# A change to a kernel

A Trainium2 kernel in raw Bass. Each change is traced through the code before it is run; then its result is given, and at the end why.

## The inputs

From the reference program:

~~~python
kernel_name = 'mk_lm_tower_d1_tok_ids1024_r4_4b7766'
~~~

The reference program's inputs, by name, type and shape:

~~~text
x: int32 [2, 2048]
L0_tok_emb_table: float32 [50257, 256]
L0_attn_Wqkv: float32 [256, 768]
L0_attn_bqkv: float32 [768]
L0_attn_Wout: float32 [256, 256]
L0_attn_bout: float32 [256]
L0_ffn_Wg: float32 [256, 8]
L0_ffn_bg: float32 [8]
L0_ffn_W1: float32 [8, 256, 1024]
L0_ffn_b1: float32 [8, 1024]
L0_ffn_W2: float32 [8, 1024, 256]
L0_ffn_b2: float32 [8, 256]
~~~

## The kernel

This version passes the check below. Parts that the changes do not touch are left out, as marked.

~~~python
from contextlib import ExitStack
import concourse.bass as bass
from concourse import mybir
F32 = mybir.dt.float32
F16 = mybir.dt.float16
BF16 = mybir.dt.bfloat16
I32 = mybir.dt.int32
U32 = mybir.dt.uint32
ALU = mybir.AluOpType
ACT = mybir.ActivationFunctionType
AX_X = mybir.AxisListType.X
P = 128
B, S, D = 2, 2048, 256
TOKENS = B * S
TILES = TOKENS // P
NB = S // P
DC = D // P
H, DH = 16, 16
PAIRS = H // 2
VW = DH + 1
E, F = 8, 1024
FC = F // P
TOPK = 2
GROUP = 4
GROUPS = TILES // GROUP
GT = GROUP * P
BLOCKS = B * (NB + 2)
PADDED = BLOCKS * P
REGION = TOKENS + P
SLOTS = TOPK * TOKENS // P + E - 1
SLOTS_RUN = SLOTS + SLOTS % 2
# ... lines 32 to 35 left out
HS = 16.0
YS = HS * WS
# ... lines 38 to 56 stand in the diff
        def sem(name):
            return top.enter_context(nc.semaphore(name))
        psum = top.enter_context(nc.psum_tensor("psum", [P, 8, 512], F32))
        psum16 = psum[:].bitcast(F16)
        w1_16 = keep("w1_16", [P, E * DC * 2 * F], F16)
        w2_16 = keep("w2_16", [P, E * FC * 2 * D], F16)
        b1_col = keep("b1_col", [P, E * FC], F32)
        wo16 = keep("wo16", [P, DC, 2, D], F16)
        wg16 = keep("wg16", [P, DC, 2, E], F16)
        bias3 = keep("bias3", [3, D + E], BF16)
        ones3 = keep("ones3", [3, P], BF16)
        ident16 = keep("ident16", [P, P], F16)
        ident32 = keep("ident32", [P, P], F32)
        before = keep("before", [P, P], BF16)
        ones_sq = keep("ones_sq", [P, P], BF16)
# ... lines 72 to 80 stand in the diff
            def sb(name, shape, dt):
                return ph.enter_context(nc.sbuf_tensor(name, shape, dt))
            idx_all = sb("idx_all", [P, TILES], I32)
            idx_col = sb("idx_col", [P, 2, GROUP], I32)
            h_t = sb("h_t", [P, 2, GROUP, D], F32)
            pe_xs = sb("pe_xs", [P, 2, GROUP, D], F32)
            x16 = sb("x16", [P, GROUP, 2, D], F16)
# ... lines 88 to 104 left out
            s_small = sem("small_loaded")
# ... lines 106 to 111 left out
            s_idx = sem("index_column_copied")
# ... lines 113 to 118 left out
            s_tr = sem("x_transposed")
# ... lines 120 to 155 left out
            def _(sp):
# ... lines 157 to 161 left out
                def load_weights(e, rows):
                    for r in rows:
# ... lines 164 to 167 left out
                        else:
                            src = w2[bass.ds(e * F + (r - 2) * 4 * P, 4 * P), :].rearrange("(c p) n -> p c n", p=P)
# ... lines 170 to 175 left out
                def step(i, r):
# ... lines 177 to 181 left out
                    for m in range(4):
                        sp.wait_ge(s_qk_lo, g * 4 + m + 1)
                        for part in range(3):
                            lo = (part == 2) if m < 2 else (part == 1)
                            if m < 2:
                                dst = q_stack[m % 2, part * P:(part + 1) * P, bass.ds(g * GT, GT)]
                            else:
                                dst = k_stack[m % 2, part * P:(part + 1) * P, bass.ds(g * GT + P + (g // (NB // GROUP)) * 2 * P, GT)]
# ... lines 190 to 201 left out
                sp.dma_start(own_weights[2][1], wout.rearrange("(c p) n -> p c n", p=P)).then_inc(s_w_in[2], 16)
                sp.dma_start(own_weights[3][1], wg.rearrange("(c p) n -> p c n", p=P)).then_inc(s_w_in[3], 16)
# ... lines 204 to 215 stand in the diff
                    for u in range(GROUP):
                        sp.wait_ge(s_h_out[r][u], GROUPS // 2 * 16)
            @block.gpsimd
            def _(pool):
                g_ = nc.gpsimd
                def gather(i, r, u):
                    t = (i * 2 + r) * GROUP + u
                    wait(pool, s_emb[r][u], i * 16)
                    g_.tensor_copy(idx_col[:, r, u:u + 1], idx_all[:, bass.ds(t, 1)]).then_inc(s_idx, 1)
# ... lines 225 to 365 left out
            def _(pe):
                def transpose(i, r):
                    g = i * 2 + r
                    wait(pe, s_xT, g * 2)
                    for u in range(GROUP):
                        pe.wait_ge(s_lo, g * GROUP + u + 1)
                        for c in range(2 * DC):
                            at = ((u % 2) * 4 + c) * P
                            last = nc.tensor.transpose(psum16[:, u // 2, at:at + P],
                                                       x16[:, u, c // DC, (c % DC) * P:(c % DC + 1) * P], ident16[:])
                        if u % 2:
                            last.then_inc(s_tr, 1)
# ... lines 378 to 403 left out
                transpose(0, 0)
# ... lines 405 to 433 stand in the diff
        self.k_stack = k_stack
        self.mask_tab = mask_tab
        self.minus_half = minus_half
        self.nc = nc
        self.ones3 = ones3
# ... lines 439 to 462 stand in the diff
        nonlocal n
        if last:
            ins.then_inc(done, 1)
            return
        ins.then_inc(step, 1)
        n += 1
        dve.wait_ge(step, n)
# ... lines 470 to 474 left out
    then(v_.scalar_tensor_tensor(out=out3, in0=tmp, scalar=sel[:, 1:2], in1=out3, op0=ALU.mult, op1=ALU.add))
    then(v_.tensor_tensor(row, row, tmp, ALU.subtract))
    then(v_.tensor_copy(tmp, row))
    then(v_.scalar_tensor_tensor(out=out3, in0=tmp, scalar=sel[:, 2:3], in1=out3, op0=ALU.mult, op1=ALU.add), last=True)
def held(eng, s_passed, *waits):
# ... lines 480 to 485 stand in the diff
def turns(eng, count, turn):
    turn(0)
    with eng.Fori(1, count) as i:
        turn(i)
ROUTE_STEPS = 16
def attend(k):
    nc, sem, psum, psum16 = k.nc, k.sem, k.psum, k.psum16
    ident16, ident32, bias3, ones3 = k.ident16, k.ident32, k.bias3, k.ones3
    with ExitStack() as ph:
        def sb(name, shape, dt):
            return ph.enter_context(nc.sbuf_tensor(name, shape, dt))
        RING = 4
# ... lines 498 to 501 left out
        hh = sb("hh", [P, 2, D], F32)
# ... lines 503 to 509 left out
        a16 = sb("a16", [P, 2, D], F16)
        stat = sb("stat2", [P, 6], F32)
# ... lines 512 to 518 stand in the diff
        gi = sb("gi", [P, 8], U32)
        member = sb("member", [P, E], BF16)
        pos_t = sb("pos_t", [P, RING, TOPK], I32)
# ... lines 522 to 533 left out
        s_h2 = sem("h2_added")
        s_h2o = sem("h2_stored")
        s_ln = sem("ln2_steps")
        s_var, s_rstd = sem("ln2_variance"), sem("ln2_inv_std")
        s_xhi, s_xlo = sem("x2_hi"), sem("x2_lo")
        s_xtr, s_x2T, s_gate = sem("x2_transposed"), sem("x2T_copied"), sem("gate_logits")
        s_gm, s_ge = sem("gate_max_negated"), sem("gate_exp")
        s_rt = sem("route_steps")
# ... lines 542 to 547 stand in the diff
        def over_tiles(eng, step, peeled=1):
# ... lines 549 to 560 left out
        def _(sp):
# ... lines 562 to 577 left out
            def load_values(i, u):
# ... lines 579 to 582 left out
                sp.dma_start(vs[:, r, :, :, :].rearrange("p j h w -> p j (h w)"),
                             k.v_rows[bass.ds(at, 3 * P), :].rearrange("(j p) n -> p j n", p=P)).then_inc(s_vl[r], 16)
            def load_residual(i, u):
                t = i * RING + u
                r = u % 2
                wait(sp, s_h2o, (t - 1) * 16)
                sp.dma_start(hh[:, r, :], k.h1_rows[bass.ds(t * P, P), :]).then_inc(s_h1[r], 16)
# ... lines 590 to 593 left out
                             mT[:]).then_inc(s_mrow[u], 16)
# ... lines 595 to 601 stand in the diff
                if known(t, 3):
                    load(*ahead(i, u, 3))
                    load_mask(*ahead(i, u, 3))
# ... lines 605 to 619 left out
            sp.wait_ge(s_h2o, TILES * 16)
        @block.gpsimd
        def _(pool):
            g_ = nc.gpsimd
            g_.memset(ks[:].rearrange("p r q t -> p (r q t)").bitcast(F32), 0.0).then_inc(s_zero, 1)
            def inv_std(t):
# ... lines 626 to 634 stand in the diff
                    held(pool, k.s_passed, (s_exp, t * PAIRS + p + 1))
                    pr = probs[:, p % 4, :, :, :]
                    g_.affine_select(out=pr[:, 0, :, :], in_=pr[:, 0, :, :], compare_op=ALU.is_ge, fill=0.0, base=0,
                                     pattern=[[0, 2], [-1, P]], channel_multiplier=1).then_inc(s_sel, 1)
                    g_.affine_select(out=pr[:, 2, :, :], in_=pr[:, 2, :, :], compare_op=ALU.is_ge, fill=0.0, base=0,
                                     pattern=[[0, 2], [1, P]], channel_multiplier=-1).then_inc(s_sel, 1)
                    if p == 2 and known(t, -2):
                        inv_std(t - 2)
                    if p in (4, 6) and known(t, -4):
                        scatter(*ahead(i, u, -4), t - 4, (p // 2 - 2,))
            over_tiles(pool, body)
            last = TILES // RING - 1
            inv_std(TILES - 2)
            scatter(last, 0, TILES - 4)
            inv_std(TILES - 1)
            for u in range(1, RING):
                scatter(last, u, TILES - RING + u)
            for u in range(RING):
                pool.wait_ge(s_sc1[u], TILES // RING * TOPK * 16)
        @block.scalar
        def _(act):
            a_ = nc.scalar
            def out_copy(t):
                wait(act, s_pv, t * PAIRS + PAIRS)
                wait(act, s_alo, t)
                a_.copy(oT[:], psum[:, 6, :]).then_inc(s_oT, 1)
            def att_hi(t):
                wait(act, s_att, t + 1)
                wait(act, s_atr, t)
                a_.copy(a16[:, 0, :], att).then_inc(s_ahi, 1)
# ... lines 665 to 671 stand in the diff
            def x_copy(t):
                wait(act, s_xtr, t + 1)
                a_.copy(actT[:].rearrange("p c t -> p (c t)"), psum16[:, 7, 0:4 * P]).then_inc(s_x2T, 1)
            def gate_exp(t):
                wait(act, s_gm, t + 1)
                wait(act, s_rt, t * ROUTE_STEPS)
                a_.activation(g8[:, 1, :], psum[:, 7, 0:E], ACT.Exp, bias=gs[:, 0:1], scale=1.0 / PS,
                              accum_out=gs[:, 1:2]).then_inc(s_ge, 1)
# ... lines 680 to 711 left out
        def _(dve):
# ... lines 713 to 745 left out
            def statistics(u, t, n):
                if n == 0:
                    wait(dve, s_h2, t + 1)
                    v_.bn_stats(stat[:], hh[:, u % 2, :]).then_inc(s_ln, 1)
# ... lines 750 to 752 left out
                if n == 2:
                    wait(dve, s_ln, t * 3 + 2)
                    v_.tensor_scalar(rstd[:, 0:1], mv[:, 1:2], EPS, XS ** -2, ALU.add, ALU.mult).then_inc(s_var, 1)
            def norm2(u, t):
                wait(dve, s_rstd, t + 1)
                wait(dve, s_xlo, t)
# ... lines 759 to 772 stand in the diff
                    wait(dve, s_ge, t + 1)
                    v_.reciprocal(gs[:, 2:3], gs[:, 1:2]).then_inc(s_rt, 1)
                if n == 1:
                    made(0)
                    v_.tensor_scalar(g8[:, 2, :], g8[:, 1, :], gs[:, 2:3], None, ALU.mult).then_inc(s_rt, 1)
                if n == 2:
                    held(dve, k.s_passed, (s_rt, t * ROUTE_STEPS + 2 + 1))
                    v_.max(g8[:, 3, :], g8[:, 2, :]).then_inc(s_rt, 1)
# ... lines 781 to 787 left out
                if n == 5:
                    made(3)
                    v_.tensor_copy(g8[:, 4, :], gi[:]).then_inc(s_rt, 1)
                if n == 6:
                    made(4)
                    v_.reciprocal(gs[:, 4:5], gs[:, 3:4]).then_inc(s_rt, 1)
                if n == 7:
                    made(5)
                    v_.tensor_scalar(g8[:, 5, :], k.iota_e[:], g8[:, 4, 0:1], None, ALU.is_equal).then_inc(s_rt, 1)
                if n == 8:
                    made(5)
# ... lines 799 to 813 stand in the diff
                    wait(dve, s_pos, t)
                    v_.tensor_tensor(g8[:, 7, :], psum[:, 7, 16:16 + E], k.base[:, r, :], ALU.add).then_inc(s_rt, 1)
                if n == 1:
                    v_.tensor_tensor(k.base[:, 1 - r, :], psum[:, 7, 16 + E:16 + 2 * E], k.base[:, r, :], ALU.add).then_inc(s_rt, 1)
                if n in (2, 3):
                    made(0)
                    c = n - 2
# ... lines 821 to 829 stand in the diff
            for t in range(2):
# ... lines 831 to 834 left out
            def step(i, u, t):
# ... lines 836 to 838 left out
                for s in range(H):
                    if known(t, 2):
                        maxima(*ahead(i, u, 2), t + 2, s)
                    if known(t, -2):
                        at = ahead(i, u, -2)
                        if s == 1:
                            residual(*at, t - 2)
# ... lines 846 to 852 stand in the diff
                            norm2(at[1], t - 2)
                        if s == 12:
                            x_lo(at[1], t - 2)
                    if known(t, -3):
                        if s == 8:
# ... lines 858 to 872 stand in the diff
                residual(last, u, t)
# ... lines 874 to 885 stand in the diff
            x_lo(RING - 2, TILES - 2)
# ... lines 887 to 898 left out
        def _(pe):
# ... lines 900 to 949 left out
            def project(t):
                wait(pe, s_aT, t + 1)
                three_pass(psum[:, 7, 0:D], actT, k.wo16, ones3[:, 0:P], bias3[:, KEPT_OUT:KEPT_OUT + D]).then_inc(s_wo, 1)
# ... lines 953 to 961 stand in the diff
                three_pass(psum[:, 7, 0:E], actT, k.wg16, ones3[:, 0:P], bias3[:, KEPT_G:KEPT_G + E]).then_inc(s_gate, 1)
            def projection_read(t):
                wait(pe, s_h2, min(t + 1, TILES) if isinstance(t, int) else t + 1)
            def rank(t):
# ... lines 966 to 968 left out
                nc.tensor.matmul(psum[:, 7, 16 + E:16 + 2 * E], k.ones_sq[:], member[:], start=True, stop=True).then_inc(s_rank, 1)
# ... lines 970 to 1014 left out
            for u in (RING - 2, RING - 1):
# ... lines 1016 to 1022 stand in the diff
    def then(ins):
        ins.then_inc(s_step, 1)
        step[0] += 1
        dve.wait_ge(s_step, step[0])
# ... lines 1027 to 1035 stand in the diff
    then(v_.tensor_copy(si[:, 0, :], up))
    then(v_.tensor_scalar(si[:, 1, :], si[:, 0, :], P.bit_length() - 1, None, ALU.arith_shift_right))
    then(v_.tensor_copy(tiles, si[:, 1, :]))
# ... lines 1039 to 1061 stand in the diff
        def sb(name, shape, dt):
# ... lines 1063 to 1092 stand in the diff
    nc, sem, psum, psum16 = k.nc, k.sem, k.psum, k.psum16
# ... lines 1094 to 1100 stand in the diff
        y = sb("y", [P, 2, D], F32)
        b2_all = sb("b2_all", [P, E * D], F32)
        s_b2 = sem("b2_loaded")
        s_x = [sem(f"rows_loaded{u}") for u in range(2)]
        s_tr = [sem(f"rows_transposed{u}") for u in range(2)]
        s_xT = [sem(f"rows_T_copied{u}") for u in range(2)]
        s_h = [sem(f"hidden_made{u}") for u in range(2)]
# ... lines 1108 to 1115 stand in the diff
            return eng.value_load(k.slot_tab[0:1, which, bass.ds(s, 1)], min_val=0, max_val=top)
        @block.sync
        def _(sp):
            sp.dma_start(b2_all[:], k.b2.to_broadcast([P, E * D])).then_inc(s_b2, 16)
# ... lines 1120 to 1134 stand in the diff
        @block.scalar
        def _(act):
            def turn(i):
                for u in range(2):
                    e = entry(act, 0, i * 2 + u)
                    wait(act, s_lo[u], i * 2)
                    for f in range(FC):
                        wait(act, s_h[u], i * 2 + f // 4 + 1)
                        nc.scalar.activation(gel[:, u, f, :], psum[:, 2 + 2 * u + f // 4, (f % 4) * P:(f % 4 + 1) * P],
                                             ACT.Gelu_apprx_tanh, bias=k.b1_col[:, bass.ds(e * FC + f, 1)],
                                             scale=1.0 / PS).then_inc(s_g[u], 1)
            turns(act, SLOTS_RUN // 2, turn)
        @block.vector
        def _(dve):
            v_ = nc.vector
            def y_copy(i, u):
                dve.wait_ge(s_y[u], i + 1)
# ... lines 1152 to 1158 stand in the diff
                    dve.wait_ge(s_g[u], i * FC + half * 4 + 4)
                    if half == 0:
                        wait(dve, s_y[u], i)
                    v_.tensor_scalar(h16[:, u, 0, c, :], gel[:, u, c, :], HS, None, ALU.mult).then_inc(s_hi[u], 1)
                    dve.wait_ge(s_hi[u], i * 2 + half + 1)
                    v_.scalar_tensor_tensor(out=h16[:, u, 1, c, :], in0=gel[:, u, c, :], scalar=HS, in1=h16[:, u, 0, c, :],
                                            op0=ALU.mult, op1=ALU.subtract).then_inc(s_lo[u], 1)
            def x_copy(i, u):
                dve.wait_ge(s_tr[u], i + 1)
                wait(dve, s_h[u], i * 2)
                v_.tensor_copy(xT[:, u, :, :].rearrange("p c t -> p (c t)"), psum16[:, u, 0:4 * P]).then_inc(s_xT[u], 1)
            dve.wait_ge(s_b2, 16)
            x_copy(0, 0)
            def step(i, u, first, last):
# ... lines 1173 to 1178 stand in the diff
            step(0, 1, False, False)
            with dve.Fori(1, SLOTS_RUN // 2 - 1) as i:
                step(i, 0, False, False)
                step(i, 1, False, False)
            step(SLOTS_RUN // 2 - 1, 0, False, False)
            step(SLOTS_RUN // 2 - 1, 1, False, True)
            y_copy(SLOTS_RUN // 2 - 1, 1)
        @block.tensor
        def _(pe):
            def transpose(i, u):
# ... lines 1189 to 1195 stand in the diff
                wait(pe, s_g[u], i * FC)
                for f in range(FC):
                    ps = psum[:, 2 + 2 * u + f // 4, (f % 4) * P:(f % 4 + 1) * P]
# ... lines 1199 to 1224 left out
            with pe.Fori(1, SLOTS_RUN // 2 - 1) as i:
                step(i, 0, False, False)
                step(i, 1, False, False)
# ... lines 1228 to 1295 stand in the diff
    inv = np.power(10000.0, (np.float32(-2.0) * i / np.float32(D)).astype(np.float64)).astype(np.float32)
    ang = pos[:, None] * inv[None, :]
    table = np.stack([np.sin(ang.astype(np.float64)), np.cos(ang.astype(np.float64))], axis=-1)
    return np.tile(table.reshape(S, D).astype(np.float32), (B, 1))
def window_masks(np):
# ... lines 1301 to 1305 left out
    return np.tile(np.where(inside, 0, NEG_BITS).reshape(NB * P, 3 * P).astype(np.uint16), (B, 1))
def kernel(x, L0_tok_emb_table, L0_attn_Wqkv, L0_attn_bqkv, L0_attn_Wout, L0_attn_bout, L0_ffn_Wg, L0_ffn_bg,
# ... lines 1308 to 1317 left out
    row = np.concatenate([lay(bqkv)[0], np.asarray(L0_attn_bout), np.asarray(L0_ffn_bg)])
# ... lines 1319 to 1321 left out
    arrays = {
# ... lines 1323 to 1333 left out
        "part_sel": np.eye(3, dtype=np.float32),
        "mask_tab": window_masks(np),
        "valid_row": np.tile(valid.reshape(1, 1, -1), (1, PAIRS, 1)),
        "iota8": np.tile(np.arange(E, dtype=np.float32), (P, 1)),
# ... lines 1338 to 1348 stand in the diff
~~~

## The check

Each version is built for the chip and then run in the instruction-level simulator with its race detector on. The run must end, and the outputs must be finite and agree with the reference within bounds. A version can fail by a data race, a semaphore race, a deadlock, NaN or inf, wrong values, a read of memory that it has not written, or a refusal by the build. The simulator fills memory that was never written with NaN and refuses most reads of bytes that still belong to an earlier tile. The race detector takes semaphore waits and drains, with what follows from them, as order. Queue order serves between TensorE's matmuls and transposes, except in the row-tile case below; on another engine it does not order a compute instruction's write after an earlier compute instruction's read, whatever the distance. It also counts as data races, when nothing orders them, two engines on one PSUM bank and 32-partition quadrant, reads included; two matmuls from different row tiles of one tiling mode into one bank and quadrant; and two Pool instructions in which different Q7 cores both read or both write the same 16 partitions, the cores being counted from each operand's start partition. A wait on an engine's compute instruction covers its earlier compute instructions. Most reads of SBUF or PSUM bytes last written under another tensor's name are refused, padding included.

## Change 1, to the kernel above

~~~diff
--- before.py
+++ after.py
@@ -38,19 +38,19 @@
 SCALE = 1.0 / D ** 0.5
 NEG_BITS = 0xF149
 ONES_ROW = 112
+XW = D + 4
+TOKEN, WEIGHTS, FIRST = D, D + 1, D + 3
 OB_QKV, OB_OUT, OB_G, OB_2 = 0, 3 * D, 4 * D, 4 * D + E
 KEPT_OUT, KEPT_G = 0, D
 WROWS = 4
 def build(nc, x_idx, emb, pe_tab, wqkv, wout, wg, w1, b1, w2, b2, biases, part_sel,
-          mask_tab, valid_row, iota8, slot_iota, region_base, part_col, out):
+          mask_tab, valid_row, iota8, slot_iota, region_base, part_col, token_of, out):
     dram = lambda n, s, d: nc.dram_tensor(n, s, d, kind="Internal").ap()
     q_stack = dram("q_stack", (2, 3 * P, TOKENS), F16)
     k_stack = dram("k_stack", (2, 3 * P, PADDED), F16)
     v_rows = dram("v_rows", (PADDED, H * VW), F32)
     h1_rows = dram("h1_rows", (TOKENS, D), F32)
-    h2_rows = dram("h2_rows", (TOKENS, D), F32)
-    x_lists = dram("x_lists", (E * REGION, 2 * D), F16)
-    y_slots = dram("y_slots", (SLOTS_RUN * P, D), F32)
+    x_lists = dram("x_lists", (E * REGION, XW), I32)
     with ExitStack() as top:
         def keep(name, shape, dt):
             return top.enter_context(nc.sbuf_tensor(name, shape, dt))
@@ -72,9 +72,8 @@
         minus_half = keep("minus_half", [P, 1], F32)
         iota_e = keep("iota_e", [P, E], F32)
         base = keep("base", [P, 2, E], F32)
-        pos_all = keep("pos_all", [P, TILES * TOPK], F32)
-        y_pos = keep("y_pos", [P, TILES * TOPK], I32)
-        w_all = keep("w_all", [P, TILES * TOPK], F32)
+        token_no = keep("token_no", [P, TILES], I32)
+        slot_expert = keep("slot_expert", [P, SLOTS_RUN], F32)
         slot_tab = keep("slot_tab", [1, 2, SLOTS_RUN], I32)
         s_passed = sem("waits_passed")
         with ExitStack() as ph:
@@ -204,12 +203,13 @@
                 sp.dma_start(sel[:], part_sel).then_inc(s_bias_in, 16)
                 sp.dma_start(brow[:], biases).then_inc(s_bias_in, 16)
                 load_positions(0, 1)
-                for dst, src in ((iota_e[:], iota8), (base[:, 0, :], region_base), (b1_col[:], b1)):
+                for dst, src in ((iota_e[:], iota8), (base[:, 0, :], region_base), (b1_col[:], b1),
+                                 (token_no[:], token_of)):
                     sp.dma_start(dst, src).then_inc(s_small, 16)
                 store_h(0, 0)
                 load_weights(0, range(WROWS))
                 group_turns(sp, step)
-                sp.wait_ge(s_small, 3 * 16)
+                sp.wait_ge(s_small, 4 * 16)
                 sp.wait_ge(s_qk_out, GROUPS * 12 * 16)
                 sp.wait_ge(s_v_out, GROUPS * 16)
                 for r in two:
@@ -405,29 +405,27 @@
                 pe.wait_ge(s_w_lo, WROWS)
                 pe.wait_ge(s_bias, 2)
                 group_turns(pe, step)
-        shared = Shared(b1_col=b1_col, b2=b2, base=base, before=before, bias3=bias3,
-                        h1_rows=h1_rows, h2_rows=h2_rows, ident16=ident16, ident32=ident32, iota_e=iota_e,
-                        k_stack=k_stack, mask_tab=mask_tab, minus_half=minus_half, nc=nc, ones3=ones3,
-                        ones_sq=ones_sq, out=out, part_col=part_col, pos_all=pos_all, psum=psum,
-                        psum16=psum16, q_stack=q_stack, s_passed=s_passed, sem=sem, slot_iota=slot_iota,
-                        slot_tab=slot_tab, v_rows=v_rows, valid_row=valid_row, w1_16=w1_16, w2_16=w2_16,
-                        w_all=w_all, wg16=wg16, wo16=wo16, x_lists=x_lists, y_pos=y_pos, y_slots=y_slots)
+        shared = Shared(b1_col=b1_col, b2=b2, base=base, before=before, bias3=bias3, h1_rows=h1_rows,
+                        ident16=ident16, ident32=ident32, iota_e=iota_e, k_stack=k_stack, mask_tab=mask_tab,
+                        minus_half=minus_half, nc=nc, ones3=ones3, ones_sq=ones_sq, out=out,
+                        part_col=part_col, psum=psum, psum16=psum16, q_stack=q_stack, s_passed=s_passed,
+                        sem=sem, slot_expert=slot_expert, slot_iota=slot_iota, slot_tab=slot_tab,
+                        token_no=token_no, v_rows=v_rows, valid_row=valid_row, w1_16=w1_16, w2_16=w2_16,
+                        wg16=wg16, wo16=wo16, x_lists=x_lists)
         attend(shared)
         plan(shared)
         experts(shared)
-        combine(shared)
 class Shared:
-    def __init__(self, b1_col, b2, base, before, bias3, h1_rows, h2_rows, ident16, ident32, iota_e,
-                 k_stack, mask_tab, minus_half, nc, ones3, ones_sq, out, part_col, pos_all, psum, psum16,
-                 q_stack, s_passed, sem, slot_iota, slot_tab, v_rows, valid_row, w1_16, w2_16, w_all, wg16,
-                 wo16, x_lists, y_pos, y_slots):
+    def __init__(self, b1_col, b2, base, before, bias3, h1_rows, ident16, ident32, iota_e, k_stack, mask_tab,
+                 minus_half, nc, ones3, ones_sq, out, part_col, psum, psum16, q_stack, s_passed, sem,
+                 slot_expert, slot_iota, slot_tab, token_no, v_rows, valid_row, w1_16, w2_16, wg16, wo16,
+                 x_lists):
         self.b1_col = b1_col
         self.b2 = b2
         self.base = base
         self.before = before
         self.bias3 = bias3
         self.h1_rows = h1_rows
-        self.h2_rows = h2_rows
         self.ident16 = ident16
         self.ident32 = ident32
         self.iota_e = iota_e
@@ -439,24 +437,22 @@
         self.ones_sq = ones_sq
         self.out = out
         self.part_col = part_col
-        self.pos_all = pos_all
         self.psum = psum
         self.psum16 = psum16
         self.q_stack = q_stack
         self.s_passed = s_passed
         self.sem = sem
+        self.slot_expert = slot_expert
         self.slot_iota = slot_iota
         self.slot_tab = slot_tab
+        self.token_no = token_no
         self.v_rows = v_rows
         self.valid_row = valid_row
         self.w1_16 = w1_16
         self.w2_16 = w2_16
-        self.w_all = w_all
         self.wg16 = wg16
         self.wo16 = wo16
         self.x_lists = x_lists
-        self.y_pos = y_pos
-        self.y_slots = y_slots
 def split_bias(dve, v_, row, tmp, out3, scale, sel, step, done):
     n = 0
     def then(ins, last=False):
@@ -480,6 +476,8 @@
     for sem, v in waits:
         wait(eng, sem, v)
     eng.sem_inc(s_passed, 1)
+def halves(rows, u, start, end):
+    return rows[:, u, start // 2:end // 2].bitcast(F16)
 def wait(eng, semaphore, value):
     if not isinstance(value, int) or value > 0:
         eng.wait_ge(semaphore, value)
@@ -512,7 +510,7 @@
         mv = sb("mv2", [P, 2], F32)
         rstd = sb("rstd2", [P, 2], F32)
         xs2 = sb("xs2", [P, D], F32)
-        x16 = sb("x16_2", [P, RING, 2 * D], F16)
+        xrow = sb("xrow", [P, RING, XW], I32)
         actT = sb("actT", [P, 2 * DC, P], F16)
         g8 = sb("g8", [P, 12, E], F32)
         gs = sb("gs", [P, 8], F32)
@@ -542,6 +540,7 @@
         s_mem, s_rank, s_pos = sem("members_marked"), sem("ranks_made"), sem("positions_made")
         s_sc1 = [sem(f"rows_scattered{u}") for u in range(RING)]
         s_po = sem("output_bank_zeroed")
+        s_tok = sem("token_number_copied")
         block = ph.enter_context(nc.Block())
         def ahead(i, u, n):
             return i + (u + n) // RING, (u + n) % RING
@@ -595,7 +594,7 @@
             def store(i, u):
                 t = i * RING + u
                 wait(sp, s_ln, t * 3 + 3)
-                sp.dma_start(k.h2_rows[bass.ds(t * P, P), :], hh[:, u % 2, :]).then_inc(s_h2o, 16)
+                sp.dma_start(k.out[bass.ds(t * P, P), :], hh[:, u % 2, :]).then_inc(s_h2o, 16)
             def body(i, u, t):
                 if known(t, 1):
                     max_row(*ahead(i, u, 1))
@@ -626,9 +625,12 @@
                 wait(pool, s_var, t + 1)
                 g_.tensor_tensor(rstd[:, 1:2], rstd[:, 0:1], k.minus_half[:], ALU.pow).then_inc(s_rstd, 1)
             def scatter(i, u, t, experts=(0, 1)):
-                held(pool, k.s_passed, (s_pos, t + 1))
+                wait(pool, s_pos, t + 1)
+                if 0 in experts:
+                    g_.tensor_copy(xrow[:, u, TOKEN:TOKEN + 1], k.token_no[:, bass.ds(t, 1)]).then_inc(s_tok, 1)
+                held(pool, k.s_passed, (s_tok, t + 1))
                 for c in experts:
-                    g_.indirect_dma_start(k.x_lists, bass.IndirectOffsetOnAxis(pos_t[:, u, c:c + 1], 0), x16[:, u, :], None)\
+                    g_.indirect_dma_start(k.x_lists, bass.IndirectOffsetOnAxis(pos_t[:, u, c:c + 1], 0), xrow[:, u, :], None)\
                       .then_inc(s_sc1[u], 16)
             def body(i, u, t):
                 for p in range(PAIRS):
@@ -665,7 +667,7 @@
             def x_hi(i, u, t):
                 wait(act, s_ln, t * 3 + 3)
                 wait(act, s_sc1[u], i * TOPK * 16)
-                a_.copy(x16[:, u, 0:D], xs2[:]).then_inc(s_xhi, 1)
+                a_.copy(halves(xrow, u, 0, D), xs2[:]).then_inc(s_xhi, 1)
             def att_copy(t):
                 wait(act, s_atr, t + 1)
                 a_.copy(actT[:].rearrange("p c t -> p (c t)"), psum16[:, 7, 0:4 * P]).then_inc(s_aT, 1)
@@ -759,14 +761,14 @@
                 v_.tensor_scalar(xs2[:], hh[:, u % 2, :], mv[:, 0:1], rstd[:, 1:2], ALU.subtract, ALU.mult).then_inc(s_ln, 1)
             def x_lo(u, t):
                 wait(dve, s_xhi, t + 1)
-                v_.tensor_tensor(x16[:, u, D:2 * D], xs2[:], x16[:, u, 0:D], ALU.subtract).then_inc(s_xlo, 1)
+                v_.tensor_tensor(halves(xrow, u, D, 2 * D), xs2[:], halves(xrow, u, 0, D), ALU.subtract).then_inc(s_xlo, 1)
             def gate_max(t):
                 held(dve, k.s_passed, (s_gate, t + 1))
                 v_.max(g8[:, 0, :], psum[:, 7, 0:E]).then_inc(s_rt, 1)
                 wait(dve, s_rt, t * ROUTE_STEPS + 1)
                 wait(dve, s_ge, t)
                 v_.tensor_scalar(gs[:, 0:1], g8[:, 0, 0:1], -1.0 / PS, None, ALU.mult).then_inc(s_gm, 1)
-            def route(t, n):
+            def route(u, t, n):
                 def made(m):
                     wait(dve, s_rt, t * ROUTE_STEPS + 2 + m)
                 if n == 0:
@@ -799,15 +801,17 @@
                     v_.tensor_scalar(g8[:, 6, :], k.iota_e[:], g8[:, 4, 1:2], None, ALU.is_equal).then_inc(s_rt, 1)
                 if n == 9:
                     made(6)
-                    v_.tensor_scalar(k.w_all[:, bass.ds(t * TOPK, TOPK)], g8[:, 3, 0:TOPK], gs[:, 4:5], None,
+                    v_.tensor_scalar(xrow[:, u, WEIGHTS:WEIGHTS + TOPK].bitcast(F32), g8[:, 3, 0:TOPK], gs[:, 4:5], None,
                                      ALU.mult).then_inc(s_rt, 1)
                 if n == 10:
+                    v_.tensor_copy(xrow[:, u, FIRST:FIRST + 1].bitcast(F32), g8[:, 4, 0:1]).then_inc(s_rt, 1)
+                if n == 11:
                     made(8)
                     wait(dve, s_rank, t)
                     v_.tensor_tensor(member[:], g8[:, 5, :], g8[:, 6, :], ALU.add).then_inc(s_mem, 1)
             def place(i, u, t, n):
                 def made(m):
-                    wait(dve, s_rt, t * ROUTE_STEPS + 12 + m)
+                    wait(dve, s_rt, t * ROUTE_STEPS + 13 + m)
                 r = u % 2
                 if n == 0:
                     wait(dve, s_rank, t + 1)
@@ -821,9 +825,6 @@
                     v_.tensor_tensor_reduce(out=g8[:, 8 + c, :], in0=g8[:, 5 + c, :], in1=g8[:, 7, :], scale=1.0, scalar=0.0,
                                             op0=ALU.mult, op1=ALU.add, accum_out=g8[:, 10, c:c + 1]).then_inc(s_rt, 1)
                 if n == 4:
-                    made(3)
-                    v_.tensor_copy(k.pos_all[:, bass.ds(t * TOPK, TOPK)], g8[:, 10, 0:TOPK]).then_inc(s_rt, 1)
-                if n == 5:
                     made(3)
                     wait(dve, s_sc1[u], i * TOPK * 16)
                     v_.tensor_copy(pos_t[:, u, :], g8[:, 10, 0:TOPK]).then_inc(s_pos, 1)
@@ -846,7 +847,7 @@
                         if s in (2, 3, 4):
                             statistics(at[1], t - 2, s - 2)
                     if known(t, -4) and s in (4, 5, 6):
-                        for n in (2 * (s - 4), 2 * (s - 4) + 1):
+                        for n in ((0, 1), (2, 3), (4,))[s - 4]:
                             place(*ahead(i, u, -4), t - 4, n)
                     if known(t, -2):
                         if s == 9:
@@ -858,15 +859,15 @@
                             gate_max(t - 3)
                         if s >= 10:
                             for n in ((0,), (1,), (2,), (3, 4), (5, 6), (7, 8))[s - 10]:
-                                route(t - 3, n)
+                                route(ahead(i, u, -3)[1], t - 3, n)
                     if known(t, -1):
                         if s == 11:
                             normalise(t - 1)
                         if s == 14:
                             att_lo(t - 1)
                 if known(t, -3):
-                    route(t - 3, 9)
-                    route(t - 3, 10)
+                    for n in (9, 10, 11):
+                        route(ahead(i, u, -3)[1], t - 3, n)
             over_tiles(dve, step, peeled=2)
             last = TILES // RING - 1
             def add_residual(u, t):
@@ -874,12 +875,12 @@
                 for n in range(3):
                     statistics(u, t, n)
             def place_all(u, t):
-                for n in range(6):
+                for n in range(5):
                     place(last, u, t, n)
             def route_all(t):
                 gate_max(t)
-                for n in range(11):
-                    route(t, n)
+                for n in range(12):
+                    route(t % RING, t, n)
             add_residual(RING - 2, TILES - 2)
             place_all(RING - 4, TILES - 4)
             norm2(RING - 2, TILES - 2)
@@ -953,9 +954,9 @@
             def x_transpose(u, t):
                 wait(pe, s_xlo, t + 1)
                 projection_read(t + 1)
-                wait(pe, s_rt, t * ROUTE_STEPS - (ROUTE_STEPS - 13))
+                wait(pe, s_rt, t * ROUTE_STEPS - (ROUTE_STEPS - 14))
                 for c in range(2 * DC):
-                    last = nc.tensor.transpose(psum16[:, 7, c * P:(c + 1) * P], x16[:, u, c * P:(c + 1) * P], ident16[:])
+                    last = nc.tensor.transpose(psum16[:, 7, c * P:(c + 1) * P], halves(xrow, u, c * P, (c + 1) * P), ident16[:])
                 last.then_inc(s_xtr, 1)
             def gate(t):
                 wait(pe, s_x2T, t + 1)
@@ -1016,7 +1017,7 @@
                 x_transpose(u, TILES - RING + u)
                 gate(TILES - RING + u)
                 rank(TILES - RING + u)
-def slot_table(dve, k, s_step, s_tail, s_in, pcol, tail, sl, sg, se, si, move):
+def slot_table(dve, k, s_step, s_tail, s_in, pcol, tail, sl, sg, se, si, rows, s_rows):
     v_ = k.nc.vector
     n = SLOTS_RUN
     step = [0]
@@ -1027,9 +1028,11 @@
     dve.wait_ge(s_in, 2 * 16)
     final = k.base[:, 0, :]
     v_.tensor_scalar(tail[:], final, pcol[:, 0:1], None, ALU.add).then_inc(s_tail, 1)
-    up, rest, tiles, ends = (se[:, j, :] for j in range(4))
-    iota, slot, exp_, skipped, row = (sl[0:1, j, :] for j in range(5))
-    ends_0, tiles_0 = ends[0:1, :], tiles[0:1, :]
+    dve.wait_ge(s_rows, 1)
+    v_.tensor_scalar(rows[:, TOKEN:TOKEN + 1], pcol[:, 0:1], float(TOKENS), None, ALU.add).then_inc(s_tail, 1)
+    up, last, tiles, ends = (se[:, j, :] for j in range(4))
+    slot, skipped, row, past, behind = (sl[:, j, :] for j in range(1, 6))
+    iota, exp_ = sl[:, 0, :], k.slot_expert[:]
     then(v_.scalar_tensor_tensor(out=up, in0=k.iota_e[:], scalar=-float(REGION), in1=final,
                                  op0=ALU.mult, op1=ALU.add))
     then(v_.tensor_scalar(up, up, float(P - 1), None, ALU.add))
@@ -1039,23 +1042,21 @@
     then(v_.tensor_copy(ends[:, 0:1], tiles[:, 0:1]))
     for e in range(1, E):
         then(v_.tensor_tensor(ends[:, e:e + 1], ends[:, e - 1:e], tiles[:, e:e + 1], ALU.add))
-    then(v_.tensor_scalar(rest[:, 0:1], ends[:, E - 1:E], -1.0, None, ALU.add))
-    then(v_.tensor_scalar(slot, iota, rest[0:1, 0:1], None, ALU.min))
-    then(v_.tensor_tensor(sg[:, 0, :, :], slot.unsqueeze(2).to_broadcast([1, n, E]), ends_0.unsqueeze(1).to_broadcast([1, n, E]), ALU.is_ge))
-    then(v_.tensor_tensor(sg[:, 1, :, :], sg[:, 0, :, :], tiles_0.unsqueeze(1).to_broadcast([1, n, E]), ALU.mult))
+    then(v_.tensor_scalar(last[:, 0:1], ends[:, E - 1:E], -1.0, None, ALU.add))
+    then(v_.tensor_scalar(slot, iota, last[:, 0:1], None, ALU.min))
+    then(v_.tensor_tensor(sg[:, 0, :, :], slot.unsqueeze(2).to_broadcast([P, n, E]), ends.unsqueeze(1).to_broadcast([P, n, E]), ALU.is_ge))
+    then(v_.tensor_tensor(sg[:, 1, :, :], sg[:, 0, :, :], tiles.unsqueeze(1).to_broadcast([P, n, E]), ALU.mult))
     then(v_.tensor_reduce(exp_, sg[:, 0, :, :], AX_X, ALU.add))
     then(v_.tensor_reduce(skipped, sg[:, 1, :, :], AX_X, ALU.add))
     then(v_.tensor_tensor(row, slot, skipped, ALU.subtract))
     then(v_.tensor_scalar(row, row, float(P), None, ALU.mult))
     then(v_.scalar_tensor_tensor(out=row, in0=exp_, scalar=float(REGION), in1=row, op0=ALU.mult, op1=ALU.add))
-    then(v_.tensor_copy(k.slot_tab[:, 0, :], exp_))
-    then(v_.tensor_copy(k.slot_tab[:, 1, :], row))
-    gap = up
-    then(v_.tensor_scalar(gap, tiles, float(P), -float(REGION), ALU.mult, ALU.add))
-    for e in range(1, E):
-        then(v_.tensor_scalar(move[:, 0, :], k.pos_all[:], float(e * REGION), gap[:, e - 1:e], ALU.is_ge, ALU.mult))
-        then(v_.tensor_tensor(move[:, 1 + e % 2, :], move[:, 0, :], k.pos_all[:] if e == 1 else move[:, 1 + (e - 1) % 2, :], ALU.add))
-    then(v_.tensor_copy(k.y_pos[:], move[:, 1 + (E - 1) % 2, :]))
+    then(v_.tensor_scalar(past, iota, ends[:, E - 1:E], None, ALU.is_ge))
+    then(v_.tensor_scalar(behind, row, -1.0, final[:, E - 1:E], ALU.mult, ALU.add))
+    then(v_.tensor_tensor(behind, behind, past, ALU.mult))
+    then(v_.tensor_tensor(row, row, behind, ALU.add))
+    then(v_.tensor_copy(k.slot_tab[:, 0, :], exp_[0:1, :]))
+    then(v_.tensor_copy(k.slot_tab[:, 1, :], row[0:1, :]))
 def plan(k):
     nc, sem = k.nc, k.sem
     with ExitStack() as ph:
@@ -1063,30 +1064,33 @@
             return ph.enter_context(nc.sbuf_tensor(name, shape, dt))
         tail = sb("tail", [P, E], I32)
         pcol = sb("pcol", [P, 1], F32)
-        zrow = sb("zrow", [P, 2 * D], F16)
-        sl = sb("sl", [1, 5, SLOTS_RUN], F32)
-        move = sb("move", [P, 3, TILES * TOPK], F32)
-        sg = sb("sg", [1, 2, SLOTS_RUN, E], F32)
+        rows = sb("empty_rows", [P, XW], I32)
+        spare = sb("spare_rows", [P, D], F32)
+        sl = sb("sl", [P, 6, SLOTS_RUN], F32)
+        sg = sb("sg", [P, 2, SLOTS_RUN, E], F32)
         se = sb("se", [P, 4, E], F32)
         si = sb("si", [P, 2, E], I32)
-        s_in, s_zrow = sem("plan_constants_loaded"), sem("zero_row_made")
-        s_tail, s_tail_out = sem("tail_rows_made"), sem("tails_zeroed")
+        s_in, s_rows, s_spare = sem("plan_constants_loaded"), sem("empty_rows_zeroed"), sem("spare_rows_zeroed")
+        s_tail, s_tail_out, s_spare_out = sem("tail_rows_made"), sem("tails_stored"), sem("spare_rows_stored")
         s_tab = sem("slot_table_steps")
         block = ph.enter_context(nc.Block())
         @block.sync
         def _(sp):
             sp.dma_start(pcol[:], k.part_col).then_inc(s_in, 16)
-            sp.dma_start(sl[0:1, 0, :], k.slot_iota).then_inc(s_in, 16)
+            sp.dma_start(sl[:, 0, :], k.slot_iota.to_broadcast([P, SLOTS_RUN])).then_inc(s_in, 16)
+            sp.wait_ge(s_spare, 1)
+            sp.dma_start(k.out[TOKENS:TOKENS + P, :], spare[:]).then_inc(s_spare_out, 16)
+            sp.wait_ge(s_spare_out, 16)
         @block.vector
         def _(dve):
-            slot_table(dve, k, s_tab, s_tail, s_in, pcol, tail, sl, sg, se, si, move)
+            slot_table(dve, k, s_tab, s_tail, s_in, pcol, tail, sl, sg, se, si, rows, s_rows)
         @block.gpsimd
         def _(pool):
-            nc.gpsimd.memset(zrow[:], 0.0).then_inc(s_zrow, 1)
-            pool.wait_ge(s_zrow, 1)
-            pool.wait_ge(s_tail, 1)
+            nc.gpsimd.memset(rows[:], 0).then_inc(s_rows, 1)
+            nc.gpsimd.memset(spare[:], 0.0).then_inc(s_spare, 1)
+            pool.wait_ge(s_tail, 2)
             for e in range(E):
-                nc.gpsimd.indirect_dma_start(k.x_lists, bass.IndirectOffsetOnAxis(tail[:, e:e + 1], 0), zrow[:], None)\
+                nc.gpsimd.indirect_dma_start(k.x_lists, bass.IndirectOffsetOnAxis(tail[:, e:e + 1], 0), rows[:], None)\
                   .then_inc(s_tail_out, 16)
             pool.wait_ge(s_tail_out, E * 16)
 def experts(k):
@@ -1094,7 +1098,9 @@
     with ExitStack() as ph:
         def sb(name, shape, dt):
             return ph.enter_context(nc.sbuf_tensor(name, shape, dt))
-        xin = sb("xin", [P, 2, 2 * D], F16)
+        xin = sb("xin", [P, 2, XW], I32)
+        token = sb("token", [P, 2], I32)
+        weight = sb("weight", [P, 2, 3], F32)
         xT = sb("xT_e", [P, 2, 2 * DC, P], F16)
         gel = sb("gel", [P, 2, FC, P], F32)
         h16 = sb("h16", [P, 2, 2, FC, P], F16)
@@ -1108,8 +1114,10 @@
         s_g = [sem(f"gelu_made{u}") for u in range(2)]
         s_hi, s_lo = [sem(f"hidden_hi{u}") for u in range(2)], [sem(f"hidden_lo{u}") for u in range(2)]
         s_y = [sem(f"y_made{u}") for u in range(2)]
+        s_m = [sem(f"token_and_weight_made{u}") for u in range(2)]
+        s_yb = [sem(f"y_bias_added{u}") for u in range(2)]
         s_yc = [sem(f"y_copied{u}") for u in range(2)]
-        s_yo = [sem(f"y_stored{u}") for u in range(2)]
+        s_yo = [sem(f"y_added_to_output{u}") for u in range(2)]
         block = ph.enter_context(nc.Block())
         def entry(eng, which, s):
             top = (E - 1, (E - 1) * REGION + TOKENS)[which]
@@ -1120,15 +1128,16 @@
             def turn(i):
                 for u in range(2):
                     row = entry(sp, 1, i * 2 + u)
-                    wait(sp, s_tr[u], i)
+                    wait(sp, s_m[u], i * 4)
                     sp.dma_start(xin[:, u, :], k.x_lists[bass.ds(row, P), :]).then_inc(s_x[u], 16)
             turns(sp, SLOTS_RUN // 2, turn)
         @block.gpsimd
         def _(pool):
             def turn(i):
                 for u in range(2):
-                    wait(pool, s_yc[u], i + 1)
-                    pool.dma_start(k.y_slots[bass.ds((i * 2 + u) * P, P), :], y[:, u, :]).then_inc(s_yo[u], 16)
+                    held(pool, k.s_passed, (s_yc[u], i + 1), (s_yo[1 - u], (i + u) * 16))
+                    nc.gpsimd.indirect_dma_start(k.out, bass.IndirectOffsetOnAxis(token[:, u:u + 1], 0), y[:, u, :], None,
+                                                 compute_op=ALU.add).then_inc(s_yo[u], 16)
             turns(pool, SLOTS_RUN // 2, turn)
             for u in range(2):
                 pool.wait_ge(s_yo[u], SLOTS_RUN // 2 * 16)
@@ -1152,7 +1161,21 @@
                 wait(dve, s_yo[u], i * 16)
                 e = entry(dve, 0, i * 2 + u)
                 v_.scalar_tensor_tensor(out=y[:, u, :], in0=psum[:, 6 + u, 0:D], scalar=1.0 / YS,
-                                        in1=b2_all[:, bass.ds(e * D, D)], op0=ALU.mult, op1=ALU.add).then_inc(s_yc[u], 1)
+                                        in1=b2_all[:, bass.ds(e * D, D)], op0=ALU.mult, op1=ALU.add).then_inc(s_yb[u], 1)
+                dve.wait_ge(s_yb[u], i + 1)
+                v_.tensor_scalar(y[:, u, :], y[:, u, :], weight[:, u, 2:3], None, ALU.mult).then_inc(s_yc[u], 1)
+            def tokens(i, u):
+                dve.wait_ge(s_x[u], (i + 1) * 16)
+                wait(dve, s_yo[u], i * 16)
+                v_.tensor_copy(token[:, u:u + 1], xin[:, u, TOKEN:TOKEN + 1]).then_inc(s_m[u], 1)
+                w = xin[:, u, WEIGHTS:FIRST + 1].bitcast(F32)
+                e = k.slot_expert[:, bass.ds(i * 2 + u, 1)]
+                v_.scalar_tensor_tensor(out=weight[:, u, 0:1], in0=w[:, 2:3], scalar=e, in1=w[:, 0:1],
+                                        op0=ALU.is_equal, op1=ALU.mult).then_inc(s_m[u], 1)
+                v_.scalar_tensor_tensor(out=weight[:, u, 1:2], in0=w[:, 2:3], scalar=e, in1=w[:, 1:2],
+                                        op0=ALU.not_equal, op1=ALU.mult).then_inc(s_m[u], 1)
+                dve.wait_ge(s_m[u], i * 4 + 3)
+                v_.tensor_tensor(weight[:, u, 2:3], weight[:, u, 0:1], weight[:, u, 1:2], ALU.add).then_inc(s_m[u], 1)
             def split(i, u):
                 for half in range(2):
                     c = slice(half * 4, half * 4 + 4)
@@ -1173,6 +1196,7 @@
                 if not last:
                     x_copy(*((i, 1) if u == 0 else (i + 1, 0)))
                 split(i, u)
+                tokens(i, u)
                 if not first:
                     y_copy(*((i, 0) if u == 1 else (i - 1, 1)))
             step(0, 0, True, False)
@@ -1189,7 +1213,7 @@
                 pe.wait_ge(s_x[u], (i + 1) * 16)
                 wait(pe, s_xT[u], i)
                 for c in range(2 * DC):
-                    last = nc.tensor.transpose(psum16[:, u, c * P:(c + 1) * P], xin[:, u, c * P:(c + 1) * P], k.ident16[:])
+                    last = nc.tensor.transpose(psum16[:, u, c * P:(c + 1) * P], halves(xin, u, c * P, (c + 1) * P), k.ident16[:])
                 last.then_inc(s_tr[u], 1)
             def hidden(i, u, e):
                 pe.wait_ge(s_xT[u], i + 1)
@@ -1228,68 +1252,6 @@
             step(SLOTS_RUN // 2 - 1, 0, False, False)
             step(SLOTS_RUN // 2 - 1, 1, False, True)
             outputs(SLOTS_RUN // 2 - 1, 1, entry(pe, 0, SLOTS_RUN - 1))
-def combine(k):
-    nc, sem = k.nc, k.sem
-    with ExitStack() as ph:
-        def sb(name, shape, dt):
-            return ph.enter_context(nc.sbuf_tensor(name, shape, dt))
-        R = 4
-        idx = sb("idx_c", [P, R, TOPK], I32)
-        yy = sb("yy", [P, R, TOPK, D], F32)
-        h2 = sb("h2_c", [P, R, D], F32)
-        o1 = sb("o1", [P, R, D], F32)
-        o2 = sb("o2", [P, R, D], F32)
-        s_idx = sem("combine_index_copied")
-        s_y = [sem(f"expert_rows_gathered{u}") for u in range(R)]
-        s_h2 = [sem(f"residual_loaded{u}") for u in range(R)]
-        s_o1, s_o2 = sem("first_expert_added"), sem("second_expert_added")
-        s_out = [sem(f"output_stored{u}") for u in range(R)]
-        block = ph.enter_context(nc.Block())
-        @block.gpsimd
-        def _(pool):
-            g_ = nc.gpsimd
-            def turn(i):
-                for u in range(R):
-                    t = i * R + u
-                    wait(pool, s_y[u], i * (TOPK * 16))
-                    g_.tensor_copy(idx[:, u, :], k.y_pos[:, bass.ds(t * TOPK, TOPK)]).then_inc(s_idx, 1)
-                    held(pool, k.s_passed, (s_idx, t + 1), (s_o2, i * R))
-                    for c in range(TOPK):
-                        g_.indirect_dma_start(yy[:, u, c, :], None, k.y_slots,
-                                              bass.IndirectOffsetOnAxis(idx[:, u, c:c + 1], 0)).then_inc(s_y[u], 16)
-            turns(pool, TILES // R, turn)
-        @block.sync
-        def _(sp):
-            def turn(i):
-                for u in range(R):
-                    wait(sp, s_o1, i * R)
-                    sp.dma_start(h2[:, u, :], k.h2_rows[bass.ds((i * R + u) * P, P), :]).then_inc(s_h2[u], 16)
-            turns(sp, TILES // R, turn)
-        @block.scalar
-        def _(act):
-            def turn(i):
-                for u in range(R):
-                    wait(act, s_o2, i * R + u + 1)
-                    act.dma_start(k.out[bass.ds((i * R + u) * P, P), :], o2[:, u, :]).then_inc(s_out[u], 16)
-            turns(act, TILES // R, turn)
-            for u in range(R):
-                act.wait_ge(s_out[u], TILES // R * 16)
-        @block.vector
-        def _(dve):
-            v_ = nc.vector
-            def turn(i):
-                for u in range(R):
-                    t = i * R + u
-                    wait(dve, s_h2[u], (i + 1) * 16)
-                    wait(dve, s_y[u], (i + 1) * (TOPK * 16))
-                    wait(dve, s_o2, i * R)
-                    v_.scalar_tensor_tensor(out=o1[:, u, :], in0=yy[:, u, 0, :], scalar=k.w_all[:, bass.ds(t * TOPK, 1)],
-                                            in1=h2[:, u, :], op0=ALU.mult, op1=ALU.add).then_inc(s_o1, 1)
-                    wait(dve, s_o1, t + 1)
-                    wait(dve, s_out[u], i * 16)
-                    v_.scalar_tensor_tensor(out=o2[:, u, :], in0=yy[:, u, 1, :], scalar=k.w_all[:, bass.ds(t * TOPK + 1, 1)],
-                                            in1=o1[:, u, :], op0=ALU.mult, op1=ALU.add).then_inc(s_o2, 1)
-            turns(dve, TILES // R, turn)
 def position_table(np):
     pos = np.arange(S, dtype=np.float32)
     i = np.arange(D // 2, dtype=np.float32)
@@ -1338,11 +1300,12 @@
         "slot_iota": np.arange(SLOTS_RUN, dtype=np.float32).reshape(1, -1),
         "region_base": np.tile(np.arange(E, dtype=np.float32) * REGION, (P, 1)),
         "part_col": np.arange(P, dtype=np.float32).reshape(P, 1),
+        "token_of": np.arange(TOKENS, dtype=np.int32).reshape(TILES, P).T,
     }
     arrays = {n: np.ascontiguousarray(a) for n, a in arrays.items()}
     nc = bacc.Bacc("TRN2", target_bir_lowering=False, num_devices=1)
     ins = [nc.dram_tensor(n, a.shape, mybir.dt.from_np(a.dtype), kind="ExternalInput").ap() for n, a in arrays.items()]
-    out = nc.dram_tensor("out", (TOKENS, D), F32, kind="ExternalOutput").ap()
+    out = nc.dram_tensor("out", (TOKENS + P, D), F32, kind="ExternalOutput").ap()
     build(nc, *ins, out)
     r = run_bass_kernel_spmd(nc, [arrays], core_ids=[0])
-    return r.results[0]["out"].reshape(B, S, D)
+    return r.results[0]["out"][:TOKENS].reshape(B, S, D)
~~~

### Trace

1. The diff, in order.
   - Constants: XW=260, TOKEN=256, WEIGHTS=257, FIRST=259. `x_lists` becomes I32; `h2_rows` and `y_slots` go.
   - Kept tensors: `token_no` and `slot_expert` replace `pos_all`, `y_pos`, `w_all`. `s_small` now counts 4 loads.
   - `Shared` fields change, `combine` goes, `halves` is new.
   - Attention: `x16` becomes `xrow`, h2 goes to `out`, Pool copies the token number (`s_tok`), route has 12 steps and place 5.
   - Plan: the table is made on 128 partitions, a `past` correction is added, and tail rows and spare rows are made.
   - Experts: `tokens`, a weight multiply (`s_yb`), a new SP wait on `s_m`, and an accumulating scatter into `out`.
   - Host: `token_of`, and `out` with 128 extra rows.

2. Layout. `halves(xrow,u,0,D)` is words 0..127, and `D..2D` is words 128..255. Token is 256, weights are 257 and 258, first is 259, so 260 words are all covered. The host array order ends in `part_col, token_of`, then `out`, matching `build`. `token_of[p,t] = 128t+p`. Its load counts in `s_small`, waited at 64 before the block ends.

3. `s_rt` accounting. `gate_max` gives 1, route 0..10 gives 11 more (12), place 0..3 gives 13..16, and place 4 and route 11 use `s_pos` and `s_mem`. The total is 16 = ROUTE_STEPS. `made(0)` in place is 16t+13, exactly after place 0; `made(3)` is 16t+16, after place 3. Route 11 uses `made(8)`=16t+10, reached by route 8, which wrote g8 row 6. Route 10 reads g8 row 4 from route 5; route 7's `made(5)` precedes it. `x_transpose(t)` waits 16t-2 = 16(t-1)+14, which is place 1 of t-1, the last reader of the rank columns. For t=0 that is -2 and is skipped. The counts agree.

4. Does the weight write hit an `xrow` slot still being scattered? Tile 4 reuses slot 0. `x_hi(1,0,4)` waits `s_sc1[0]` >= 32, both DMAs of tile 0. DVE's `x_lo` waits `s_xhi` >= 5 before route(4), so route 9 and 10 follow both DMA reads. A middle tile 17 (i=4,u=1) needs 128, four tiles of 32. The epilogue's `route(t % RING, ...)` picks slots 1, 2, 3 for 29..31. Closed.

5. Token copy on Pool. It follows `s_pos` >= t+1, and place 4 waited `s_sc1[u]` >= 32i before incrementing, so the older DMA of that slot has read word 256. Only experts containing 0 copy: p=4 gives (0,) and p=6 gives (1,), and the default tuple includes 0. Tiles 0..27 in the loop and 28..31 after it make 32 increments, each waited as t+1. The DMA reads hi (ACT, through `s_xhi`), lo and weights (DVE, through `s_pos`) and token (`s_tok`). All 260 words are ordered and written.

6. Plan. `s_rows` is waited by DVE before it writes `rows[:, TOKEN]`; Pool waits `s_tail` 2, which gives it both DVE writes. `sl` has 6 rows: iota and five unpacked. `final` and `tiles` exist on all partitions. `slot_iota` is broadcast by the form `b2` uses. The spare-row DMA waits `s_spare`, and its completion is waited too. Every `then` waits its own step.

7. Could a surplus slot add an expert's rows twice? SLOTS=71, SLOTS_RUN=72. With, say, 68 used, slots 68..71 have `past`=1, so row = row + (final[7]-row) = final[7]. That is where expert 7's 128 empty rows start, each with weight 0 and token TOKENS+p. The largest value, 7*REGION+TOKENS, equals `entry`'s bound. No duplicate addition occurs.

8. Rows in one accumulating scatter must be unique, as the Trainium skill's DMA page says duplicates lose addends. An expert's list has distinct tokens; a final partial tile has real tokens plus TOKENS+0, +1, ..., all distinct. At most 127 padding rows are needed and 128 are written. The largest token is 4223, within 4224 rows of `out`.

9. The same page says an accumulating DMA beside another on the same bytes loses writes unless the earlier semaphore is awaited. Trip (0,0): no wait on `s_yo[1]`. (0,1): `s_yo[0]` >= 16. (1,0): `s_yo[1]` >= 16. (35,1): `s_yo[0]` >= 576. All are full serial waits. The h2 stores were awaited by `s_h2o` at TILES*16 in the attention block.

10. SP now waits `s_m[u]` >= 4i and no longer `s_tr`. Is PE's read of `xin` still protected? DVE's `x_copy(i-1,u)` waits `s_tr[u]` >= i and precedes `tokens(i-1,u)`, whose increments SP awaits. DVE's own reads end by count 4i. Both readers are covered.

11. Does this wait close a cycle? load(i+1,0) needs tokens(i,0), after split(i,0), which needs GELUs of hidden(i,0). The transposed tile is first needed in DVE step(i,1) by `x_copy(i+1,0)`, after tokens(i,0). load(i,1) needs tokens(i-1,1), done in the step before its `x_copy`. PE's step order is in left-out lines; nothing printed puts transpose(i+1,0) ahead of hidden(i,0). tokens(i,0) needs `s_yo[0]` >= 16i: y_copy(i-1,0) ran in step(i-1,1), and its scatter needs y_copy(i-2,1), from step(i-1,0). tokens(i,1) needs y_copy(i-1,1), run in step(i,0). No cycle is visible.

12. DVE read-after-write on `weight[:,u,2:3]`: `y_copy` does not name `s_m`. It waits `s_yb[u]` >= i+1, whose instruction comes after the tokens add, so that wait covers the add. Inside `tokens`, 4i+3 covers columns 0 and 1. Rewriting `token` and `weight` follows `s_yo[u]` >= 16i, behind the old DMA and the old multiply. The in-place `y` multiply waits `s_yb`, and Pool waits `s_yc`.

13. Values: `w[:,2:3]` is the first expert; equality picks w0 and inequality w1. Bias is added before weighting, giving w*(y+b2). Zero words bitcast to 0.0, so padding stays finite. Token integers stay below 2^24. Space: kept tensors shrink by 352 bytes, `xrow` grows by 64, and experts' additions are tens of bytes.

14. The riskiest new access is the read-modify-write of `out` by successive slots, closed by `(s_yo[1 - u], (i + u) * 16)`; next is the `xin` reload, closed by `s_m` behind `x_copy`. What remains is PE's unprinted step order and the builder's acceptance of the accumulating scatter. The forecast is that the version passes.

Verdict before the run: it passes the check (chance of passing: 86 in 100).

### Result

The version passed the check.

## Why change 1 passed

A near version produced NaN or inf:

~~~text
NonfiniteError: x16_2 has 8 nan elements, 0.01201923076923077%
~~~

From that version to this one (the hunks that bear on the fault; 9 others are left out):

~~~diff
--- before.py
+++ after.py
@@ -39,5 +39,6 @@
 NEG_BITS = 0xF149
 ONES_ROW = 112
-XW = 2 * D + 8
+XW = D + 4
+TOKEN, WEIGHTS, FIRST = D, D + 1, D + 3
 OB_QKV, OB_OUT, OB_G, OB_2 = 0, 3 * D, 4 * D, 4 * D + E
 KEPT_OUT, KEPT_G = 0, D
@@ -50,5 +51,5 @@
     v_rows = dram("v_rows", (PADDED, H * VW), F32)
     h1_rows = dram("h1_rows", (TOKENS, D), F32)
-    x_lists = dram("x_lists", (E * REGION, XW), F16)
+    x_lists = dram("x_lists", (E * REGION, XW), I32)
     with ExitStack() as top:
         def keep(name, shape, dt):
@@ -476,4 +477,6 @@
         wait(eng, sem, v)
     eng.sem_inc(s_passed, 1)
+def halves(rows, u, start, end):
+    return rows[:, u, start // 2:end // 2].bitcast(F16)
 def wait(eng, semaphore, value):
     if not isinstance(value, int) or value > 0:
@@ -508,5 +511,5 @@
         rstd = sb("rstd2", [P, 2], F32)
         xs2 = sb("xs2", [P, D], F32)
-        x16 = sb("x16_2", [P, RING, XW], F16)
+        xrow = sb("xrow", [P, RING, XW], I32)
         actT = sb("actT", [P, 2 * DC, P], F16)
         g8 = sb("g8", [P, 12, E], F32)
@@ -625,8 +628,8 @@
                 wait(pool, s_pos, t + 1)
                 if 0 in experts:
-                    g_.tensor_copy(x16[:, u, 2 * D:2 * D + 2].bitcast(I32), k.token_no[:, bass.ds(t, 1)]).then_inc(s_tok, 1)
+                    g_.tensor_copy(xrow[:, u, TOKEN:TOKEN + 1], k.token_no[:, bass.ds(t, 1)]).then_inc(s_tok, 1)
                 held(pool, k.s_passed, (s_tok, t + 1))
                 for c in experts:
-                    g_.indirect_dma_start(k.x_lists, bass.IndirectOffsetOnAxis(pos_t[:, u, c:c + 1], 0), x16[:, u, :], None)\
+                    g_.indirect_dma_start(k.x_lists, bass.IndirectOffsetOnAxis(pos_t[:, u, c:c + 1], 0), xrow[:, u, :], None)\
                       .then_inc(s_sc1[u], 16)
             def body(i, u, t):
@@ -799,8 +802,8 @@
                 if n == 9:
                     made(6)
-                    v_.tensor_scalar(x16[:, u, 2 * D + 2:2 * D + 6].bitcast(F32), g8[:, 3, 0:TOPK], gs[:, 4:5], None,
+                    v_.tensor_scalar(xrow[:, u, WEIGHTS:WEIGHTS + TOPK].bitcast(F32), g8[:, 3, 0:TOPK], gs[:, 4:5], None,
                                      ALU.mult).then_inc(s_rt, 1)
                 if n == 10:
-                    v_.tensor_copy(x16[:, u, 2 * D + 6:2 * D + 8].bitcast(F32), g8[:, 4, 0:1]).then_inc(s_rt, 1)
+                    v_.tensor_copy(xrow[:, u, FIRST:FIRST + 1].bitcast(F32), g8[:, 4, 0:1]).then_inc(s_rt, 1)
                 if n == 11:
                     made(8)
~~~

The packed row mixes three kinds of bytes: fp16 activations, an int32 token and fp32 weights. It could most easily have broken on the dtype through which the scatter reads it, which is the declared one, since `xrow[:, u, :]` takes no bitcast. `xrow = sb("xrow", [P, RING, XW], I32)` and the I32 `x_lists` keep the scatter's source integer, so no bit pattern in it is a NaN. The fp16 parts are seen only through `halves`, and the weights only through `.bitcast(F32)`.

The near version held the same 1040 bytes as 520 F16 elements. Its message gives 8 NaN as 0.01201923076923077% of the elements, which makes 66560 = 128 * 520. That is one slot, `x16[:, u, :]`, the operand of `indirect_dma_start`, so the scatter is the likely reader.

The likely source is the low half of a weight that route 9 wrote through `.bitcast(F32)`. Low mantissa bits are nearly arbitrary, and about 1 in 32 patterns has an all-ones fp16 exponent. With 256 weights in a slot that gives about 8. Tokens below 4096, and first-expert numbers 0 to 7 as fp32, give no fp16 NaN pattern.

The rule is the simulator's: it tests most operands that an instruction or a DMA reads for NaN in the dtype of the view through which it is read. The near version's scatter read `x16[:, u, :]` with no bitcast, so as F16. The Trainium skill's DMA page puts a cast only where source and destination dtypes differ or the destination is float32r. Both were F16, so on a chip the bytes would likely have moved unchanged (not run).

The trace in hindsight. The forecast was right, but the trace never tested the row's dtype, which is what the near version broke. Step 2 laid out the 260 words, and step 13 checked only that zero words bitcast to 0.0. The steps that carried the pass were 9 (serial accumulates), 10 (`xin` reload) and 7 (surplus slots).

Step 8 is false in "At most 127 padding rows are needed": a surplus slot, as step 7 itself says, reads all 128 rows from `final[7]`. The 128 written rows still suffice.

Steps 11 and 14 rested on PE's left-out step order. The result settles that doubt for the simulator, and also the build's acceptance of the accumulating scatter.

To carry over. When a change packs integers or fp32 values beside fp16 data in one row, check the dtype under which every DMA reads the whole row. This check tests a row that a DMA reads through a float view for NaN, while a read of the same bytes through an integer view passes, whatever dtype the tile was declared with; float views of the parts are, in most reads, tested in their own dtype.
